# Mirrored gather-buffer order for odd tiles, with the end-of-tile hand-over on the tensor engine reworked to match

A Trainium2 kernel in raw Bass, reviewed for correctness before it was run.

## The reference

~~~python
import numpy as np
import jax
import jax.numpy as jnp
def _softmax(x, axis=-1):
    return jax.nn.softmax(x, axis=axis)
def _gelu(x):
    return jax.nn.gelu(x, approximate=True)
def _silu(x):
    return jax.nn.silu(x)
def _sigmoid(x):
    return jax.nn.sigmoid(x)
def _layernorm(x, axis=-1, eps=1e-05):
    m = jnp.mean(x, axis=axis, keepdims=True)
    v = jnp.var(x, axis=axis, keepdims=True)
    return (x - m) / jnp.sqrt(v + eps)
def _scatter_add(tgt, idx, src, axis=0):
    return tgt.at[idx].add(src)
def _segment_sum(src, seg, n):
    return jax.ops.segment_sum(src, seg, n)
kernel_name = 'mk_adj_resnorm_d1_adj_r2_0559c7'
def setup_inputs(seed: int=0):
    np.random.seed(seed)
    _w = jnp.asarray
    def _rec_inputs():
        import jax
        import jax.numpy as jnp
        _gk = jax.random.key(seed)
        x = -0.0002928 + 1 * jax.random.normal(jax.random.fold_in(_gk, 1), (8192, 256), jnp.float32)
        _w = (1.0 + jnp.arange(8192, dtype=jnp.float32)) ** (-0.5)
        _w = _w / _w.mean()
        _pij = jnp.clip(0.000488281 * _w[:, None] * _w[None, :], 0.0, 1.0)
        _a = jax.random.uniform(jax.random.fold_in(_gk, 2), (8192, 8192)) < _pij
        adj = _a.astype(jnp.int32)
        return (x, adj)
    x, adj = _rec_inputs()
    def _L0_gnn_setup():
        import jax, jax.numpy as jnp
        import numpy as np
        EPS = 1e-08
        key = jax.random.key(seed)
        k1, k2, k3 = jax.random.split(key, 3)
        N, IN_DIM, OUT_DIM = (4096, 256, 256)
        h = jax.random.normal(k1, (N, IN_DIM), dtype=jnp.float32)
        adj = jax.random.randint(k2, (N, N), 0, 2, dtype=jnp.int32)
        W = jax.random.normal(k3, (OUT_DIM, IN_DIM), dtype=jnp.float32) * (1.0 / np.sqrt(IN_DIM))
        return {'h': h, 'adj': adj, 'W': W}
    _L0_gnn_all = _L0_gnn_setup()
    _L0_gnn_in = {k: v for k, v in _L0_gnn_all.items() if k in ('W',)}
    del _L0_gnn_all
    return {'x': x, 'adj': adj, 'L0_gnn_W': _L0_gnn_in['W']}
def reference(x, adj, L0_gnn_W):
    import jax
    import jax.numpy as jnp
    def _L0_gnn_ref(h, adj, W):
        import jax, jax.numpy as jnp
        import numpy as np
        EPS = 1e-08
        Wh = h @ W.T
        N = Wh.shape[0]
        norms = jnp.linalg.norm(Wh, axis=1, keepdims=True)
        sim = Wh @ Wh.T / (norms * norms.T + EPS)
        mask = (adj > 0) | jnp.eye(N, dtype=bool)
        sim_masked = jnp.where(mask, sim, -jnp.inf)
        alpha = jax.nn.softmax(sim_masked, axis=1)
        return alpha @ Wh
    x = _layernorm(x + _L0_gnn_ref(x, adj, L0_gnn_W), axis=-1)
    return x
_drawn_inputs = setup_inputs
def setup_inputs(seed=0):
    import zlib
    import numpy as np
    out = dict(_drawn_inputs(seed))
    spreads = {}
    factors = {}
    for name, (base, spread) in spreads.items():
        noise = np.random.default_rng([zlib.crc32(name.encode()), seed]).standard_normal(out[name].shape)
        drawn = base * np.exp(spread * noise) if base else spread * noise
        out[name] = jnp.asarray(drawn.astype(out[name].dtype))
    for name, factor in factors.items():
        out[name] = (out[name] * factor).astype(out[name].dtype)
    return out
~~~

## The kernel before

This version passed the check below.

~~~python
from contextlib import ExitStack
import numpy as np
import concourse.bass as bass
from concourse import mybir
F32 = mybir.dt.float32
F32R = mybir.dt.float32r
BF16 = mybir.dt.bfloat16
I32 = mybir.dt.int32
U32 = mybir.dt.uint32
ALU = mybir.AluOpType
ACT = mybir.ActivationFunctionType
AX = mybir.AxisListType
P = 128
N = 8192
D = 256
KD = D // P
NT = N // P
NQ = 8
QC = N // NQ
QB = QC // P
BITS = 16
G = P // BITS
RND = 8
PAIRS = 8
TW = D + 2
ONE, RN = D, D + 1
P0 = 8
XR = 4
RING = 8
EPS_LN = 1e-5
TINY = 1e-36
EPS_SIM = 1e-8
FAR = 2.0
FLOOR = -3e20
PLENTY = NT * (N // P // 2) + 1
MASKED = -1e30
C_ID, C_BLK, C_PACK, C_LANE = 0, P, P + NT, P + NT + G
C_HALF, C_TINY, C_EPS, C_F = C_LANE + 1, C_LANE + 2, C_LANE + 3, C_LANE + 4
I_BIT, I_DIAG, I_N = 0, BITS, BITS + G
def build(nc, xT, x, adj, wT, cf, ci, out):
    table = nc.dram_tensor("table", (N, TW), F32).ap()
    inverse = nc.dram_tensor("inverse", (1, N), F32).ap()
    ctx = ExitStack()
    with ctx:
        def sb(name, shape, dt):
            return ctx.enter_context(nc.sbuf_tensor(name, shape, dt))
        def sem(name):
            return ctx.enter_context(nc.semaphore(name))
        whT = sb("whT", [P, KD, N], F32)
        adj_sb = sb("adj_sb", [P, 2 * NQ - 1, QC], I32)
        mask = sb("mask", [P, NQ, QC], BF16)
        bias = sb("bias", [P, 2, N], BF16)
        gat = sb("gat", [P, PAIRS, 2, TW], F32)
        gT = sb("gT", [P, 2, KD, 2, P], F32)
        prob = sb("prob", [P, 2, 2, P], F32)
        own = sb("own", [P, G], I32)
        keys = sb("keys", [P, G, NT], F32)
        base = sb("base", [P, NT], F32)
        used = sb("used", [P, NT], F32)
        small = sb("small", [P, 3], F32)
        most = sb("most", [1, 3], I32)
        topb = sb("topb", [P, RND], F32)
        topk = sb("topk", [P, G, RND], F32)
        topi = sb("topi", [P, G, RND], I32)
        bits = sb("bits", [P, RND, G, BITS], I32)
        rows = sb("rows", [P, 2, NT], U32)
        rows_now = sb("rows_now", [P, PAIRS, 2], U32)
        xyz = sb("xyz", [P, 4, D], F32)
        stats = sb("stats", [P, 6], F32)
        mv = sb("mv", [P, 2, 2], F32)
        rstd = sb("rstd", [P, 2, 2], F32)
        cf_sb = sb("cf_sb", [P, C_F], F32)
        ci_sb = sb("ci_sb", [P, I_N], I32)
        idb = sb("idb", [P, P], BF16)
        idr = sb("idr", [P, P], F32R)
        packw = sb("packw", [P, G], BF16)
        zeros = sb("zeros", [P, P], BF16)
        wT_sb = mask[:, :, :].rearrange("p q c -> p (q c)").bitcast(F32)[:, 0:KD * D].rearrange("p (k o) -> p k o", k=KD)
        den, count = small[:, 0:2], small[:, 2:3]
        ident = idr[:, :].bitcast(F32)
        x_ring = xyz[:, :, :].rearrange("p r (k n) -> p r k n", k=KD)
        unit = prob[:, :, :, :].rearrange("p a b c -> p a (b c)")
        tab = bias[:, 1, :].bitcast(F32)[:, 0:RING * TW].rearrange("p (r w) -> p r w", r=RING)
        r_row = cf_sb[:, C_ID:C_ID + P]
        factor = bits[:, 0:1, :, :].rearrange("p s g k -> p (s g k)").bitcast(F32)
        junk = gT[:, 0, 0, :, :].rearrange("p b c -> p (b c)")
        ssq, ssg = gT[:, 1, 0, 0, 0:P0], gT[:, 1, 0, 0, P0:2 * P0]
        def bank(name):
            return ctx.enter_context(nc.psum_tensor(name, [P, 512], F32))
        words_ps = [bank("words0"), bank("words1")]
        gT_ps = [bank("gT0"), bank("gT1")]
        s_ps = [bank("s0"), bank("s1")]
        o_ps = [bank("o0"), bank("o1")]
        consts_in = sem("consts_in")
        consts_ready = sem("consts_ready")
        x_in = [sem(f"x_in{k}") for k in range(XR // 2)]
        wh_done = sem("wh_done")
        tab_copied = sem("tab_copied")
        ss_ready = sem("ss_ready")
        r_ready = sem("r_ready")
        unit_ready = sem("unit_ready")
        unitT_done = sem("unitT_done")
        unitT_saved = sem("unitT_saved")
        tab_stored = [sem(f"tab_stored{k}") for k in range(RING // 2)]
        table_ready = sem("table_ready")
        adj_in = [[sem(f"adj_in{a}{q}") for q in range(NQ)] for a in range(2)]
        conv_done = sem("conv_done")
        packed = sem("packed")
        count_ready = sem("count_ready")
        words_read = sem("words_read")
        countT_done = sem("countT_done")
        sel_done = sem("sel_done")
        g_ready = [sem(f"g_ready{k}") for k in range(PAIRS)]
        g_free = [sem(f"g_free{k}") for k in range(PAIRS)]
        gT_done = sem("gT_done")
        gT_saved = sem("gT_saved")
        s_done = sem("s_done")
        prob_ready = sem("prob_ready")
        tile_done = sem("tile_done")
        r_kept = sem("r_kept")
        far_ready = sem("far_ready")
        inverse_in = sem("inverse_in")
        farT_done = sem("farT_done")
        mode_ready = sem("mode_ready")
        row_in = sem("row_in")
        row_used = sem("row_used")
        corrected = sem("corrected")
        res_in = [sem("res_in0"), sem("res_in1")]
        y_read = sem("y_read")
        var_ready = sem("var_ready")
        rstd_ready = sem("rstd_ready")
        z_ready = sem("z_ready")
        stored = [sem("stored0"), sem("stored1")]
        dve_step = sem("dve_step")
        pool_step = sem("pool_step")
        def pairs_of(eng, a, tile_no):
            selected = eng.snap(tile_no)
            eng.wait_ge(consts_in, 48)
            eng.wait_ge(sel_done, selected)
            top = eng.value_load(most[0:1, a:a + 1], min_val=1, max_val=NT)
            eng.reg_add(tile_no, tile_no, 1)
            return eng.snap((top + 1) >> 1)
        def wait(eng, s, value):
            if not isinstance(value, int) or value > 0:
                eng.wait_ge(s, value)
        def tiles(eng, body):
            for t in range(3):
                body(t, t % 2)
            with eng.Fori(0, (NT - 6) // 2) as i:
                body(2 * i + 3, 1)
                body(2 * i + 4, 0)
            for t in range(NT - 3, NT):
                body(t, t % 2)
        def buffer(a, b):
            return (b + a * PAIRS // 2) % PAIRS
        def pass_of(r):
            return nc.s_assert_within(r, 0, NT // (2 * PAIRS) - 1, skip_runtime_bounds_check_because="a lane has 64 columns")
        def ring(t):
            return xyz[:, t % 4, :] if isinstance(t, int) else xyz[:, bass.ds(t & 3, 1), :].rearrange("p r d -> p (r d)")
        def adj_part(a, q):
            return adj_sb[:, 2 * NQ - 2 if q == NQ - 1 else a * (NQ - 1) + q, :]
        def half(t):
            return t // 2 if isinstance(t, int) else (t >> 1)
        block = ctx.enter_context(nc.Block())
        @block.sync
        def _(sp):
            sp.dma_start(cf_sb[:, :], cf).then_inc(consts_in, 16)
            sp.dma_start(ci_sb[:, :], ci).then_inc(consts_in, 16)
            sp.dma_start(wT_sb[:, :, :], wT.rearrange("(k p) o -> p k o", p=P)).then_inc(consts_in, 16)
            def load_adj(t, a, q):
                used = NQ * t + q + 1 - (NQ if q == NQ - 1 else 2 * NQ)
                before = 16 * (half(t) + (1 if q >= 2 else a))
                if not isinstance(t, int):
                    used, before = sp.snap(used), sp.snap(before)
                    sp.wait_ge(consts_in, 48)
                wait(sp, conv_done, used)
                if not isinstance(t, int) or t >= 2:
                    sp.wait_ge(adj_in[a if q >= 2 else 1 - a][(q - 2) % NQ], before)
                sp.dma_start(adj_part(a, q), adj[bass.ds(t * P, P), q * QC:(q + 1) * QC]).then_inc(adj_in[a][q], 16)
            def project(i, load):
                for k in range(0, P0, 2):
                    m = P0 * i + k
                    wait(sp, wh_done, m - 2)
                    sp.dma_start(x_ring[:, k % XR:k % XR + 2, :, :].rearrange("p a k n -> p a (k n)"),
                                 xT[m:m + 2, :, :, :].rearrange("a p k n -> p a (k n)")).then_inc(x_in[k % XR // 2], 16)
                    if m >= 4:
                        store(m - 4)
                    if k % 4 == 2 and m < NT - 2:
                        load(k // 4)
            def store(m):
                sp.wait_ge(r_ready, m + 2)
                k = m % RING
                sp.dma_start(table[m * P:(m + 2) * P, :].rearrange("(a p) w -> p a w", p=P), tab[:, k:k + 2, :]).then_inc(tab_stored[k // 2], 16)
            for i in range(P0):
                project(i, lambda h: load_adj(i // 4, i // 4, i % 4 * 2 + h))
            for m in (NT - 4, NT - 2):
                store(m)
            for k in range(RING // 2):
                sp.wait_ge(tab_stored[k], 16 * NT // RING)
            sp.sem_inc(table_ready, 1)
            place = sp.alloc_register("place")
            def load_res(t, a):
                gone = 16 * half(t - 2)
                if isinstance(t, int):
                    to = ring(t)
                else:
                    sp.reg_mov(place, t & 3)
                    at = nc.s_assert_within(sp.snap(place), 0, 3, skip_runtime_bounds_check_because="two bits")
                    to = xyz[:, bass.ds(at, 1), :].rearrange("p r d -> p (r d)")
                wait(sp, y_read, t - 1)
                if not isinstance(t, int) or t >= 4:
                    sp.wait_ge(stored[a], gone)
                sp.dma_start(to, x[bass.ds(t * P, P), :]).then_inc(res_in[a], 16)
            def store_out(t, a):
                sp.wait_ge(z_ready, t + 1)
                sp.dma_start(out[bass.ds(t * P, P), :], ring(t)).then_inc(stored[a], 16)
            load_adj(1, 1, NQ - 1)
            for t in range(2, 8):
                for q in range(NQ):
                    load_adj(t, t % 2, q)
                if t >= 4:
                    load_res(t - 4, t % 2)
            with sp.Fori(4, NT // 2) as i:
                for a in range(2):
                    store_out(2 * i + a - 8, a)
                    for q in range(NQ):
                        load_adj(2 * i + a, a, q)
                    load_res(2 * i + a - 4, a)
            for t in range(NT, NT + 8):
                store_out(t - 8, t % 2)
                if t < NT + 4:
                    load_res(t - 4, t % 2)
            for a in range(2):
                sp.wait_ge(stored[a], 16 * NT // 2)
        @block.gpsimd
        def _(pool):
            pool.memset(gat[:, :, :, :], 0.0).then_inc(consts_ready, 1)
            pool.memset(tab[:, :, ONE:ONE + 1], 1.0).then_inc(pool_step, 1)
            pool.memset(zeros[:, :], 0.0).then_inc(consts_ready, 1)
            def project(i):
                for k in range(P0):
                    m = P0 * i + k
                    pool.sem_clear(pool_step)
                    pool.wait_ge(ss_ready, m + 1)
                    pool.tensor_tensor(ssg[:, k:k + 1], ssq[:, k:k + 1], cf_sb[:, C_TINY:C_TINY + 1], ALU.add).then_inc(pool_step, 1)
                    pool.wait_ge(pool_step, 1)
                    pool.tensor_tensor(tab[:, k % RING, RN:RN + 1], ssg[:, k:k + 1], cf_sb[:, C_HALF:C_HALF + 1], ALU.pow).then_inc(r_ready, 1)
            pool.wait_ge(pool_step, 1)
            pool.wait_ge(consts_in, 48)
            project(0)
            with pool.Fori(1, P0) as i:
                project(i)
            pool.wait_ge(table_ready, 1)
            tile_no = pool.alloc_register("tile_no")
            pool.reg_mov(tile_no, 1)
            uses = [pool.alloc_register(f"uses{k}") for k in range(PAIRS)]
            for u in uses:
                pool.reg_mov(u, 1)
            def gather(a, r, b):
                k = buffer(a, b)
                pool.sem_clear(pool_step)
                pool.wait_ge(g_free[k], pool.snap(uses[k]))
                pool.tensor_copy(rows_now[:, k, :], rows[:, a, bass.ds((r * PAIRS + b) * 2, 2)]).then_inc(pool_step, 1)
                pool.wait_ge(pool_step, 1)
                for s in range(2):
                    pool.indirect_dma_start(
                        out=gat[:, k, s, :], out_offset=None, in_=table,
                        in_offset=bass.IndirectOffsetOnAxis(ap=rows_now[:, k, s:s + 1], axis=0),
                        bounds_check=N - 1, oob_is_err=False).then_inc(g_ready[k], 16)
                pool.reg_add(uses[k], uses[k], 1)
            def inverse_dev(t, a):
                pool.sem_clear(pool_step)
                pool.wait_ge(var_ready, t + 1)
                pool.tensor_tensor(rstd[:, a, 0:1], mv[:, a, 1:2], cf_sb[:, C_EPS:C_EPS + 1], ALU.add).then_inc(pool_step, 1)
                pool.wait_ge(pool_step, 1)
                pool.tensor_tensor(rstd[:, a, 1:2], rstd[:, a, 0:1], cf_sb[:, C_HALF:C_HALF + 1], ALU.pow).then_inc(rstd_ready, 1)
            pool.wait_ge(mode_ready, 1)
            slow = pool.value_load(most[0:1, 2:3], min_val=0, max_val=1)
            with pool.If(slow > 0):
                pool.dma_start(inverse[0:1, :].rearrange("o (n w) -> (o n) w", w=1), table[:, RN:RN + 1], allow_slow_non_contiguous=True).then_inc(inverse_in, 16)
                pool.wait_ge(inverse_in, 16)
            def load_row(t):
                wait(pool, row_used, t)
                pool.dma_start(r_row, inverse[0:1, bass.ds(t * P, P)].broadcast_to([P, P])).then_inc(row_in, 16)
            def tile(t, a):
                if not isinstance(t, int) or t >= 3:
                    inverse_dev(t - 3, 1 - a)
                pairs = pairs_of(pool, a, tile_no)
                with pool.If(slow > 0):
                    load_row(t)
                def step(r, b):
                    with pool.If(r * PAIRS + b < pairs):
                        gather(a, r, b)
                        if b + 1 < PAIRS:
                            step(r, b + 1)
                with pool.Fori(0, (pairs + (PAIRS - 1)) >> 3) as r:
                    r = pass_of(r)
                    gather(a, r, 0)
                    step(r, 1)
            tiles(pool, tile)
            for t in range(NT - 3, NT):
                inverse_dev(t, t % 2)
        @block.vector
        def _(dve):
            step = [0]
            def restart():
                dve.sem_clear(dve_step)
                step[0] = 0
            def then(ins):
                step[0] += 1
                ins.then_inc(dve_step, 1)
                dve.wait_ge(dve_step, step[0])
            dve.wait_ge(consts_in, 48)
            dve.tensor_copy(idb[:, :], cf_sb[:, C_ID:C_ID + P]).then_inc(consts_ready, 1)
            dve.tensor_copy(idr[:, :], cf_sb[:, C_ID:C_ID + P]).then_inc(consts_ready, 1)
            dve.tensor_copy(packw[:, :], cf_sb[:, C_PACK:C_PACK + G]).then_inc(consts_ready, 1)
            def normalise(m, k):
                dve.wait_ge(r_ready, m + 1)
                wait(dve, unitT_done, m - 1)
                dve.tensor_scalar(unit[:, k % 2, :], tab[:, k, 0:D], tab[:, k, RN:RN + 1], None, ALU.mult).then_inc(unit_ready, 1)
                dve.tensor_copy(base[:, bass.ds(m, 1)], tab[:, k, RN:RN + 1]).then_inc(r_kept, 1)
            def project(i):
                for k in range(P0):
                    m = P0 * i + k
                    dve.wait_ge(wh_done, m + 1)
                    wait(dve, tab_stored[k // 2], 16 * i)
                    dve.tensor_copy(tab[:, k, 0:D], s_ps[k % 2][:, 0:D]).then_inc(tab_copied, 1)
                    if not isinstance(m, int) or m >= 2:
                        normalise(m - 2, (k - 2) % P0)
            project(0)
            with dve.Fori(1, P0) as i:
                project(i)
            for m in range(NT - 2, NT):
                normalise(m, m % P0)
            def select_round(a, r):
                dve.max(topb[:, :], base[:, :])
                for g in range(G):
                    last = dve.max(topk[:, g, :], keys[:, g, :])
                then(last)
                dve.tensor_scalar(rows[:, a, bass.ds(r * RND, RND)], topb[:, :], -1.0 / 512, cf_sb[:, C_LANE:C_LANE + 1], ALU.mult, ALU.add)
                then(dve.tensor_copy(topi[:, :, :], topk[:, :, :]))
                then(dve.tensor_tensor(bits[:, :, :, :],
                                       topi[:, :, :].rearrange("p g (s o) -> p s g o", o=1).broadcast_to([P, RND, G, BITS]),
                                       ci_sb[:, I_BIT:I_BIT + BITS].rearrange("p (u v k) -> p u v k", u=1, v=1).broadcast_to([P, RND, G, BITS]),
                                       ALU.bitwise_and))
                then(dve.tensor_scalar(bias[:, a, bass.ds(r * RND * P, RND * P)], bits[:, :, :, :].rearrange("p s g k -> p (s g k)"),
                                       0.0, MASKED, ALU.is_equal, ALU.mult))
            def convert(t, a):
                for q in range(NQ):
                    dve.wait_ge(adj_in[a][q], 16 * (half(t) + 1))
                    wait(dve, packed, NQ * t + q + 1 - NQ)
                    dve.tensor_scalar(mask[:, q, :], adj_part(a, q), 0, None, ALU.is_gt).then_inc(conv_done, 1)
            def make_keys(t, a):
                restart()
                dve.wait_ge(packed, NQ * t + NQ)
                by_block = words_ps[a][:, :].rearrange("p (b g) -> p b g", g=G)
                dve.tensor_copy(own[:, :], words_ps[a][:, bass.ds(t * G, G)])
                then(dve.tensor_reduce(used[:, :], by_block, AX.X, ALU.max))
                here = used[:, bass.ds(t, 1)]
                dve.tensor_tensor(own[:, :], own[:, :], ci_sb[:, I_DIAG:I_DIAG + G], ALU.bitwise_or)
                then(dve.tensor_scalar(here, here, 1.0, None, ALU.add))
                then(dve.tensor_scalar(base[:, :], used[:, :], 0.0, None, ALU.is_gt))
                dve.tensor_reduce(count[:, :], base[:, :], AX.X, ALU.add).then_inc(count_ready, 1)
                then(dve.tensor_tensor(base[:, :], base[:, :], cf_sb[:, C_BLK:C_BLK + NT], ALU.mult))
                then(dve.tensor_tensor(keys[:, :, :], words_ps[a][:, :].rearrange("p (b g) -> p g b", g=G),
                                       base[:, :].rearrange("p (o b) -> p o b", o=1).broadcast_to([P, G, NT]), ALU.add))
                dve.sem_inc(words_read, 1)
                then(dve.tensor_scalar(keys[:, :, bass.ds(t, 1)].rearrange("p g o -> p (g o)"), own[:, :], base[:, bass.ds(t, 1)], None, ALU.add))
            def select(t, a):
                restart()
                if isinstance(t, int) and t == 1:
                    dve.wait_ge(table_ready, 1)
                wait(dve, tile_done, t - 1)
                dve.wait_ge(countT_done, t + 1)
                dve.tensor_reduce(most[0:1, a:a + 1], words_ps[a][0:1, 0:P], AX.X, ALU.max).then_inc(dve_step, 1)
                step[0] += 1
                select_round(a, 0)
                top = dve.value_load(most[0:1, a:a + 1], min_val=1, max_val=NT)
                with dve.If(top > RND):
                    with dve.Fori(1, (top + (RND - 1)) >> 3) as r:
                        r = nc.s_assert_within(r, 1, NT // RND - 1, skip_runtime_bounds_check_because="a lane has 64 columns")
                        restart()
                        then(dve.scalar_tensor_tensor(keys[:, :, :], base[:, :].rearrange("p (o b) -> p o b", o=1).broadcast_to([P, G, NT]),
                                                      topb[:, RND - 1:RND], keys[:, :, :], ALU.is_lt, ALU.mult))
                        then(dve.scalar_tensor_tensor(base[:, :], base[:, :], topb[:, RND - 1:RND], base[:, :], ALU.is_lt, ALU.mult))
                        select_round(a, r)
                dve.sem_inc(sel_done, 1)
            def residual(t, a):
                restart()
                dve.wait_ge(tile_done, t + 1)
                dve.wait_ge(res_in[a], 16 * (half(t) + 1))
                then(dve.reciprocal(den[:, a:a + 1], o_ps[a][:, ONE:ONE + 1]))
                then(dve.scalar_tensor_tensor(ring(t), o_ps[a][:, 0:D], den[:, a:a + 1], ring(t), ALU.mult, ALU.add))
                dve.sem_inc(y_read, 1)
                then(dve.bn_stats(stats[:, :], ring(t)))
                dve.bn_aggr(mv[:, a, :], stats[:, :]).then_inc(var_ready, 1)
            def scale_rows(t, a):
                dve.wait_ge(rstd_ready, t + 1)
                wait(dve, stored[a], 16 * half(t))
                dve.tensor_scalar(ring(t), ring(t), mv[:, a, 0:1], rstd[:, a, 1:2], ALU.subtract, ALU.mult).then_inc(z_ready, 1)
            seen = dve.alloc_register("seen")
            dve.reg_mov(seen, 2)
            row_loads = dve.alloc_register("row_loads")
            dve.reg_mov(row_loads, 16)
            def correct(t, a):
                with dve.If(slow > 0):
                    restart()
                    loaded = dve.snap(row_loads)
                    dve.wait_ge(consts_in, 48)
                    dve.wait_ge(row_in, loaded)
                    top = dve.value_load(most[0:1, a:a + 1], min_val=1, max_val=NT)
                    pairs = dve.snap((top + 1) >> 1)
                    dve.reg_add(row_loads, row_loads, 16)
                    def one(j, b):
                        k = (j + a * (PAIRS // 2)) & (PAIRS - 1)
                        restart()
                        dve.wait_ge(s_done, dve.snap(seen))
                        for s in range(2):
                            r_j = gat[:, bass.ds(k, 1), s, RN:RN + 1].rearrange("p o w -> p (o w)")
                            ps = s_ps[b][:, s * P:(s + 1) * P]
                            then(dve.tensor_scalar(factor, r_row, r_j, None, ALU.mult))
                            then(dve.tensor_scalar(factor, factor, EPS_SIM, 1.0, ALU.mult, ALU.add))
                            then(dve.reciprocal(factor, factor))
                            then(dve.tensor_tensor(factor, ps, factor, ALU.mult))
                            then(dve.tensor_scalar(ps, factor, FLOOR, None, ALU.max))
                        dve.sem_inc(corrected, 1)
                        dve.reg_add(seen, seen, 1)
                    with dve.Fori(0, (pairs + 1) >> 1) as r:
                        r = nc.s_assert_within(r, 0, NT // 4 - 1, skip_runtime_bounds_check_because="a lane has 64 columns")
                        one(2 * r, 0)
                        with dve.If(2 * r + 1 < pairs):
                            one(2 * r + 1, 1)
                    dve.sem_inc(row_used, 1)
            def tile(t, a):
                select(t, a)
                if not isinstance(t, int) or t >= 1:
                    correct(t - 1, 1 - a)
                if not isinstance(t, int) or t >= 4:
                    scale_rows(t - 4, a)
                if not isinstance(t, int) or t >= 2:
                    residual(t - 2, a)
                if not isinstance(t, int) or t + 1 < NT:
                    make_keys(t + 1, 1 - a)
                if not isinstance(t, int) or t + 2 < NT:
                    convert(t + 2, a)
            restart()
            dve.wait_ge(r_kept, NT)
            then(dve.tensor_reduce(count[:, :], base[:, :], AX.X, ALU.max))
            dve.sem_inc(far_ready, 1)
            convert(0, 0)
            dve.wait_ge(farT_done, 1)
            then(dve.tensor_reduce(den[0:1, 0:1], o_ps[0][0:1, 0:P], AX.X, ALU.max))
            then(dve.tensor_scalar(most[0:1, 2:3], den[0:1, 0:1], FAR, None, ALU.is_gt))
            slow = dve.value_load(most[0:1, 2:3], min_val=0, max_val=1)
            dve.sem_inc(mode_ready, 1)
            dve.sem_inc(corrected, 1)
            with dve.If(slow == 0):
                dve.sem_inc(corrected, PLENTY)
            make_keys(0, 0)
            convert(1, 1)
            for t in range(4):
                tile(t, t % 2)
            with dve.Fori(2, NT // 2 - 1) as i:
                tile(2 * i, 0)
                tile(2 * i + 1, 1)
            for t in range(NT - 2, NT):
                tile(t, t % 2)
            correct(NT - 1, (NT - 1) % 2)
            for t in range(NT, NT + 4):
                scale_rows(t - 4, t % 2)
                if t < NT + 2:
                    residual(t - 2, t % 2)
        @block.scalar
        def _(act):
            def save_unitT(m, k):
                act.wait_ge(unitT_done, m + 1)
                act.activation(whT[:, :, bass.ds(m * P, P)], gT_ps[k % 2][:, 0:D].rearrange("p (k n) -> p k n", k=KD), ACT.Copy).then_inc(unitT_saved, 1)
            def project(i):
                for k in range(P0):
                    m = P0 * i + k
                    act.wait_ge(tab_copied, m + 1)
                    wait(act, ss_ready, m)
                    wait(act, r_ready, m - P0 + 1)
                    act.activation(junk, tab[:, k, 0:D], ACT.Square, accum_out=ssq[:, k:k + 1]).then_inc(ss_ready, 1)
                    if not isinstance(m, int) or m >= 3:
                        save_unitT(m - 3, (k - 3) % P0)
            project(0)
            with act.Fori(1, P0) as i:
                project(i)
            for m in range(NT - 3, NT):
                save_unitT(m, m % P0)
            act.wait_ge(r_ready, NT)
            pair = act.alloc_register("pair")
            act.reg_mov(pair, 1)
            tile_no = act.alloc_register("tile_no")
            act.reg_mov(tile_no, 1)
            act.activation(junk[0:1, 0:1], junk[0:1, 0:1], ACT.Copy).then_inc(prob_ready, 1)
            act.wait_ge(prob_ready, 1)
            def save_gT(b):
                act.wait_ge(gT_done, act.snap(pair))
                act.activation(gT[:, b % 2, :, :, :].rearrange("p k s n -> p (k s n)"), gT_ps[b % 2][:, :], ACT.Copy).then_inc(gT_saved, 1)
            def exps(a, b):
                act.wait_ge(s_done, act.snap(pair))
                act.wait_ge(corrected, act.snap(pair))
                for s in range(2):
                    last = act.activation(prob[:, b % 2, s, :], s_ps[b % 2][:, s * P:(s + 1) * P], ACT.Exp, scale=gat[:, buffer(a, b), s, RN:RN + 1])
                last.then_inc(prob_ready, 1)
            def tile(t, a):
                pairs = pairs_of(act, a, tile_no)
                def step(r, b):
                    with act.If(r * PAIRS + b < pairs):
                        save_gT(b)
                        exps(a, b - 1)
                        act.reg_add(pair, pair, 1)
                        if b + 1 < PAIRS:
                            step(r, b + 1)
                        else:
                            with act.If(r * PAIRS + PAIRS == pairs):
                                exps(a, b)
                    with act.Else():
                        exps(a, b - 1)
                with act.Fori(0, (pairs + (PAIRS - 1)) >> 3) as r:
                    with act.If(r > 0):
                        save_gT(0)
                        exps(a, PAIRS - 1)
                    with act.Else():
                        save_gT(0)
                    act.reg_add(pair, pair, 1)
                    step(r, 1)
            for t in range(2):
                tile(t, t % 2)
            with act.Fori(1, NT // 2) as i:
                tile(2 * i, 0)
                tile(2 * i + 1, 1)
        @block.tensor
        def _(pe):
            pe.wait_ge(consts_in, 48)
            pe.wait_ge(consts_ready, 5)
            def unitT(m, k):
                pe.wait_ge(unit_ready, m + 1)
                wait(pe, unitT_saved, m - 1)
                for h in range(KD):
                    last = pe.transpose(gT_ps[k % 2][:, h * P:(h + 1) * P], unit[:, k % 2, h * P:(h + 1) * P], ident)
                last.then_inc(unitT_done, 1)
            def project(i):
                for k in range(P0):
                    m = P0 * i + k
                    pe.wait_ge(x_in[k % XR // 2], 16 * (2 * i + k // XR + 1))
                    wait(pe, tab_copied, m - 1)
                    for h in range(KD):
                        last = pe.matmul(s_ps[k % 2][:, 0:D], x_ring[:, k % XR, h, :], wT_sb[:, h, :], start=(h == 0), stop=(h == KD - 1))
                    last.then_inc(wh_done, 1)
                    if not isinstance(m, int) or m >= 3:
                        unitT(m - 3, (k - 3) % P0)
            project(0)
            with pe.Fori(1, P0) as i:
                project(i)
            for m in range(NT - 3, NT):
                unitT(m, m % P0)
            pe.wait_ge(unitT_saved, NT)
            for k in range(PAIRS):
                pe.matmul(o_ps[0][:, k:k + 1], zeros[:, :], zeros[:, 0:1], start=True, stop=True).then_inc(g_free[k], 1)
            pe.matmul(o_ps[0][:, PAIRS:PAIRS + 1], zeros[:, :], zeros[:, 0:1], start=True, stop=True).then_inc(s_done, 1)
            pe.wait_ge(far_ready, 1)
            pe.matmul(o_ps[0][0:1, 0:P], count[:, :], ident, start=True, stop=True).then_inc(farT_done, 1)
            pair = pe.alloc_register("pair")
            landed = [pe.alloc_register(f"landed{k}") for k in range(PAIRS)]
            pe.reg_mov(pair, 0)
            tile_no = pe.alloc_register("tile_no")
            pe.reg_mov(tile_no, 1)
            for u in landed:
                pe.reg_mov(u, 32)
            def transposes(a, b):
                k = buffer(a, b)
                pe.wait_ge(g_ready[k], pe.snap(landed[k]))
                for s in range(2):
                    for h in range(KD):
                        last = pe.transpose(gT_ps[b % 2][:, (2 * h + s) * P:(2 * h + s + 1) * P].bitcast(F32R),
                                            gat[:, k, s, h * P:(h + 1) * P].bitcast(F32R), idr[:, :])
                last.then_inc(gT_done, 1)
                pe.reg_add(landed[k], landed[k], 32)
            def products(t, a, r, b, n):
                pe.wait_ge(gT_saved, n)
                ps = s_ps[b % 2]
                pe.matmul(ps[:, 0:2 * P], idb[:, :], bias[:, a, bass.ds((r * PAIRS + b) * 2 * P, 2 * P)], start=True, stop=False, skip_group_check=True)
                for s in range(2):
                    for h in range(KD):
                        last = pe.matmul(ps[:, s * P:(s + 1) * P], gT[:, b % 2, h, s, :], whT[:, h, bass.ds(t * P, P)],
                                         start=False, stop=(h == KD - 1), skip_group_check=True)
                last.then_inc(s_done, 1)
            def add_up(a, b, n):
                pe.wait_ge(prob_ready, n)
                for s in range(2):
                    last = pe.matmul(o_ps[a][:, 0:D + 1], prob[:, b % 2, s, :], gat[:, buffer(a, b), s, 0:D + 1], start=False, stop=False, skip_group_check=True)
                last.then_inc(g_free[buffer(a, b)], 1)
            def attend(t, a, pairs):
                wait(pe, y_read, t - 1)
                pe.matmul(o_ps[a][:, 0:D + 2], zeros[:, :], zeros[:, 0:1].broadcast_to([P, D + 2]), start=True, stop=False, skip_group_check=True)
                def finish(r, b):
                    more = not isinstance(t, int) or t + 1 < NT
                    held = buffer(1 - a, 0) in (buffer(a, b), buffer(a, b - 1))
                    products(t, a, r, b, pe.snap(pair))
                    if more and not held:
                        transposes(1 - a, 0)
                    if b >= 1:
                        add_up(a, b - 1, pe.snap(pair))
                    else:
                        with pe.If(pairs > 1):
                            add_up(a, PAIRS - 1, pe.snap(pair))
                    add_up(a, b, pe.snap(pair) + 1)
                    if more and held:
                        transposes(1 - a, 0)
                    pe.reg_add(pair, pair, 1)
                def step(r, b):
                    with pe.If(r * PAIRS + b < pairs):
                        products(t, a, r, b - 1, pe.snap(pair))
                        transposes(a, b)
                        if b >= 2:
                            add_up(a, b - 2, pe.snap(pair))
                        else:
                            with pe.If(r > 0):
                                add_up(a, PAIRS - 1, pe.snap(pair))
                        pe.reg_add(pair, pair, 1)
                        if b + 1 < PAIRS:
                            step(r, b + 1)
                        else:
                            with pe.If(r * PAIRS + PAIRS == pairs):
                                finish(r, b)
                    with pe.Else():
                        finish(r, b - 1)
                with pe.Fori(0, (pairs + (PAIRS - 1)) >> 3) as r:
                    r = pass_of(r)
                    with pe.If(r > 0):
                        products(t, a, pass_of(r - 1), PAIRS - 1, pe.snap(pair))
                        transposes(a, 0)
                        add_up(a, PAIRS - 2, pe.snap(pair))
                        pe.reg_add(pair, pair, 1)
                    step(r, 1)
                pe.matmul(o_ps[a][:, D:D + 2], zeros[:, :], zeros[:, 0:2], start=False, stop=True, skip_group_check=True).then_inc(tile_done, 1)
            def pack(t, a):
                for q in range(NQ):
                    pe.wait_ge(conv_done, NQ * t + q + 1)
                    for b in range(QB):
                        at = (q * QB + b) * G
                        last = pe.matmul(words_ps[a][:, at:at + G], mask[:, q, b * P:(b + 1) * P], packw[:, :], start=True, stop=True)
                    last.then_inc(packed, 1)
            def transpose_count(t, a):
                pe.wait_ge(count_ready, t + 1)
                pe.wait_ge(words_read, t + 1)
                pe.matmul(words_ps[a][0:1, 0:P], count[:, :], ident, start=True, stop=True).then_inc(countT_done, 1)
            def tile(t, a):
                if not isinstance(t, int) or t + 1 < NT:
                    transpose_count(t + 1, 1 - a)
                pairs = pairs_of(pe, a, tile_no)
                if not isinstance(t, int) or t + 2 < NT:
                    pack(t + 2, a)
                attend(t, a, pairs)
            pack(0, 0)
            transpose_count(0, 0)
            pack(1, 1)
            transposes(0, 0)
            pe.reg_add(pair, pair, 1)
            tiles(pe, tile)
def kernel(x, adj, L0_gnn_W):
    from concourse import bacc
    from concourse.bass_utils import run_bass_kernel_spmd
    cf = np.zeros((P, C_F), np.float32)
    lane = np.arange(P)
    cf[:, C_ID:C_ID + P] = np.eye(P)
    cf[:, C_BLK:C_BLK + NT] = (NT - np.arange(NT)) * 65536.0
    cf[lane, C_PACK + lane // BITS] = 2.0 ** (lane % BITS)
    cf[:, C_LANE] = N + lane
    cf[:, C_HALF], cf[:, C_TINY], cf[:, C_EPS] = -0.5, TINY, EPS_LN
    ci = np.zeros((P, I_N), np.int32)
    ci[:, I_BIT:I_BIT + BITS] = 1 << np.arange(BITS)
    ci[lane, I_DIAG + lane // BITS] = 1 << (lane % BITS)
    x, adj, w = np.asarray(x), np.asarray(adj), np.asarray(L0_gnn_W)
    arrays = {
        "xT": np.ascontiguousarray(x.reshape(NT, P, KD, P).transpose(0, 3, 2, 1)),
        "x": np.ascontiguousarray(x),
        "adj": np.ascontiguousarray(adj),
        "wT": np.ascontiguousarray(w.T),
        "cf": cf,
        "ci": ci,
    }
    nc = bacc.Bacc("TRN2", target_bir_lowering=False, num_devices=1)
    args = [nc.dram_tensor(n, a.shape, mybir.dt.from_np(a.dtype), kind="ExternalInput").ap() for n, a in arrays.items()]
    out = nc.dram_tensor("out", (N, D), F32, kind="ExternalOutput").ap()
    build(nc, *args, out)
    return run_bass_kernel_spmd(nc, [arrays], core_ids=[0]).results[0]["out"]
~~~

## The change

The eight gather buffers are now used in ascending order by even tiles and in descending order by odd tiles, instead of odd tiles starting four slots further on. A tile then starts on the buffer that its predecessor reaches last, so short tiles leave the next tile's first buffers free and gathers can run further ahead. The first transposes of the next tile are held back only where its first buffer is the one the last pair still occupies. The closing matmul that signals `tile_done` moves into `finish`, directly after the last `add_up`, so the vector engine can start on the residual before any held transposes.

~~~diff
--- before.py
+++ after.py
@@ -151,9 +151,9 @@
                 body(2 * i + 4, 0)
             for t in range(NT - 3, NT):
                 body(t, t % 2)
         def buffer(a, b):
-            return (b + a * PAIRS // 2) % PAIRS
+            return PAIRS - 1 - b if a else b
         def pass_of(r):
             return nc.s_assert_within(r, 0, NT // (2 * PAIRS) - 1, skip_runtime_bounds_check_because="a lane has 64 columns")
         def ring(t):
             return xyz[:, t % 4, :] if isinstance(t, int) else xyz[:, bass.ds(t & 3, 1), :].rearrange("p r d -> p (r d)")
@@ -411,9 +411,9 @@
                     top = dve.value_load(most[0:1, a:a + 1], min_val=1, max_val=NT)
                     pairs = dve.snap((top + 1) >> 1)
                     dve.reg_add(row_loads, row_loads, 16)
                     def one(j, b):
-                        k = (j + a * (PAIRS // 2)) & (PAIRS - 1)
+                        k = PAIRS - 1 - (j & (PAIRS - 1)) if a else j & (PAIRS - 1)
                         restart()
                         dve.wait_ge(s_done, dve.snap(seen))
                         for s in range(2):
                             r_j = gat[:, bass.ds(k, 1), s, RN:RN + 1].rearrange("p o w -> p (o w)")
@@ -597,9 +597,9 @@
                 wait(pe, y_read, t - 1)
                 pe.matmul(o_ps[a][:, 0:D + 2], zeros[:, :], zeros[:, 0:1].broadcast_to([P, D + 2]), start=True, stop=False, skip_group_check=True)
                 def finish(r, b):
                     more = not isinstance(t, int) or t + 1 < NT
-                    held = buffer(1 - a, 0) in (buffer(a, b), buffer(a, b - 1))
+                    held = buffer(1 - a, 0) == buffer(a, b)
                     products(t, a, r, b, pe.snap(pair))
                     if more and not held:
                         transposes(1 - a, 0)
                     if b >= 1:
@@ -607,8 +607,9 @@
                     else:
                         with pe.If(pairs > 1):
                             add_up(a, PAIRS - 1, pe.snap(pair))
                     add_up(a, b, pe.snap(pair) + 1)
+                    pe.matmul(o_ps[a][:, D:D + 2], zeros[:, :], zeros[:, 0:2], start=False, stop=True, skip_group_check=True).then_inc(tile_done, 1)
                     if more and held:
                         transposes(1 - a, 0)
                     pe.reg_add(pair, pair, 1)
                 def step(r, b):
@@ -635,9 +636,8 @@
                         transposes(a, 0)
                         add_up(a, PAIRS - 2, pe.snap(pair))
                         pe.reg_add(pair, pair, 1)
                     step(r, 1)
-                pe.matmul(o_ps[a][:, D:D + 2], zeros[:, :], zeros[:, 0:2], start=False, stop=True, skip_group_check=True).then_inc(tile_done, 1)
             def pack(t, a):
                 for q in range(NQ):
                     pe.wait_ge(conv_done, NQ * t + q + 1)
                     for b in range(QB):
~~~

## The check

The check is the build for the chip, then a run in the instruction-level simulator with its race detector on. The run must end, and the outputs must be finite and agree with the reference within bounds. The ways it can end:

A. it passes
B. a data race: two accesses to the same memory (SBUF, PSUM or DRAM) that nothing orders, a PSUM bank conflict among them
C. a semaphore race: a wait that different increments can meet, or an increment or clear that is not ordered with a wait and can change what the wait sees
D. deadlock or hang: instructions wait on each other for ever, whether the build finds the cycle, the simulator stops, or the run times out
E. NaN or inf turns up in an output or on the way
F. wrong values: finite, but they differ from the reference by more than the check allows
G. a read of memory that was never written or still holds another tile's data, or an access out of bounds
H. the build refuses the kernel: no space, an operand or instruction that the hardware rules do not allow, or a check of the builder such as low-precision accumulation
I. the chip stops the program with an error

## The review, before the run

**Least trusted: `held` in `finish`, when the last pair has b = 0 in a later round.** The PE issues in order. With `held` false, `transposes(1 - a, 0)` runs before the pending `add_up` calls. It waits on `g_ready[buffer(1-a,0)]`. The Pool issues that gather only after `pool.wait_ge(g_free[k], pool.snap(uses[k]))`, so every earlier `add_up` on that buffer must already have been issued.

The next tile's first buffer is 7 after an even tile and 0 after an odd one. Both equal `buffer(a, 7)`. The buffers not yet freed on entry to `finish` are:
- b = 1..6: slots b-1 and b. Neither is slot 7, so transposing early is safe.
- b = 7: `held` is true and the transposes follow both `add_up` calls. Safe.
- b = 0, r = 0 (one pair): only slot 0 is pending. Safe.
- b = 0, r > 0 (pairs = 9, 17, 25): slot 7 of the previous round is pending. It is freed by `with pe.If(pairs > 1): add_up(a, PAIRS - 1, ...)`, which stands after the early transposes.

In that last case `held` compares buffer 7 with buffer 0 and is false. The PE waits for a gather into buffer 7. The Pool waits for `g_free[7]`, which the PE would raise a few instructions later. Neither can move. The old rotation put the next tile's first buffer at slot 4, so the pending slot 7 never mattered.

**Does the data reach 9 or 17 pairs?** `pairs = (top+1)>>1`, where `top` is the largest number of used blocks over 128 lanes. The edge probability is about 1.016/sqrt(ij) with 1-based indices. Per-lane counts over the union of a tile's 128 rows are roughly:
- tile 0: mean 21.7, deviation 3.6, maximum near 31. 33 or 34 (17 pairs) has a chance near 0.18.
- tile 1: mean 11.7, deviation 2.9, maximum near 19–20. 17 or 18 (9 pairs) near 0.18.
- tile 2: mean 9.5, deviation 2.6, maximum near 16–17. 17 or 18 near 0.5.
- tile 3: mean 8.4, deviation 2.5. Near 0.15. Later tiles add a few percent.

At least one such tile appears with a chance near 0.73. None of them is the last tile, so `more` is true. One hit stops the run.

**`tile_done` count.** `finish` runs once per tile: either in the `Else` of the first failing `step`, or under `r*PAIRS + PAIRS == pairs`. Non-final rounds take neither path. There is one increment per tile, as before.

**`o_ps[a]`.** The closing matmul follows the last `add_up`, and only `gT_ps` is written after it in `finish`. `residual` waits for `tile_done`, and reuse of the bank waits for `y_read`. Safe.

**`bias`, `rows`, `most`.** `select(t)` waits for `tile_done >= t-1`. All products of tile t-2 precede its closing matmul, so the earlier signal releases nothing still in use.

**`gT_ps`, `gT`, `s_ps`.** Early transposes write `gT_ps[0]` after `products` has waited for `gT_saved`. The next tile's `products` follow the `prob_ready` waits of both `add_up` calls. Unchanged and safe.

**`gat`, `rows_now`.** Pool, ACT and PE all use the same static `buffer`. The initial `g_free` increment and `uses` starting at 1 still agree, and `landed` advances by 32 per use. No overwrite in flight.

**`correct`.** `k = PAIRS - 1 - (j & (PAIRS - 1))` mirrors `buffer` and stays in 0..7. The branch does not run here: norms of Wh are near 16, so the inverse is far below `FAR = 2.0`. It is still built, and an integer minus a register expression is new in this kernel, which leaves a small build risk.

**Numerics.** Order of sums and operand types are unchanged, so results match if the run ends.

Chances: A 0.22, B 0.02, C 0.01, D 0.69, E 0.01, F 0.01, G 0.01, H 0.03, I 0.00.

Forecast: D.

## The result

The version deadlocked.

~~~text
DeadlockException: Deadlock detected!
simulate(): machine quiescent with 14 timeline(s) still parked — deadlock:
  core 0 I-12724: parked on SemWait { wait: SyncWait { sync_type: semaphore, id: 153, ant_name: Some("g_free7"), wait_mode: sem_ge_reg, wait_value: None, wait_reg: Some("Pool_Pool_uses7_snap_1556") }, receive_overhead_ns: 8 }
  core 0 I-349: parked on SemWait { wait: SyncWait { sync_type: semaphore, id: 132, ant_name: Some("conv_done"), wait_mode: sem_ge_imm, wait_value: Some(56), wait_reg: None }, receive_overhead_ns: 0 }
  core 0 I-3955: parked on SemWait { wait: SyncWait { sync_type: semaphore, id: 158, ant_name: Some("tile_done"), wait_mode: sem_ge_reg, wait_value: None, wait_reg: Some("DVE_tmp_3951") }, receive_overhead_ns: 11 }
  core 0 I-6259: parked on SemWait { wait: SyncWait { sync_type: semaphore, id: 154, ant_name: Some("gT_done"), wait_mode: sem_ge_reg, wait_value: None, wait_reg: Some("Activation_Activation_pair_snap_6256") }, receive_overhead_ns: 8 }
  core 0 I-6260: parked on DeviceAcquire { device: Engine { engine: Activation, component: WAIT_STAGE }, role: OTHER, parts: DeviceParts { mask: 65535, mode: 0 } }
  core 0 I-8978: parked on DeviceAcquire { device: Engine { engine: PE, component: WAIT_STAGE }, role: OTHER, parts: DeviceParts { mask: 65535, mode: 0 } }
  core 0 I-8978: parked on SemWait { wait: SyncWait { sync_type: semaphore, id: 145, ant_name: Some("g_ready7"), wait_mode: sem_ge_reg, wait_value: None, wait_reg: Some("PE_PE_landed7_snap_8975") }, receive_overhead_ns: 29 }
  core 0 I-8979: parked on DeviceAcquire { device: Engine { engine: PE, component: WAIT_STAGE }, role: OTHER, parts: DeviceParts { mask: 65535, mode: 0 } }
  core 0 I-8980: parked on DeviceAcquire { device: Engine { engine: PE, component: WAIT_STAGE }, role: OTHER, parts: DeviceParts { mask: 65535, mode: 0 } }
  core 0 I-8981: parked on DeviceAcquire { device: Engine { engine: PE, component: WAIT_STAGE }, role: OTHER, parts: DeviceParts { mask: 65535, mode: 0 } }
  core 0 I-8982: parked on DeviceAcquire { device: Engine { engine: PE, component: WAIT_STAGE }, role: OTHER, parts: DeviceParts { mask: 65535, mode: 0 } }
  Core 0: PE waits for PL, PL waits for PE.
  The program has branches, so an instruction said to be still to come may never run.
  Core 0: PE is stuck at I-8978 (Matmult, kernel.py:578): g_ready7 (Sem145) is 128 and must be >= 160. PL I-1573 (DMACopy, kernel.py:266) would add 16, but comes 3 instructions after I-12724, where PL is stuck; 9 more instructions would add to it.
[cut]
~~~

## The repair

A later version passed the same check. Against the failing version:

~~~diff
--- before.py
+++ after.py
@@ -600,13 +600,13 @@
                     more = not isinstance(t, int) or t + 1 < NT
                     held = buffer(1 - a, 0) == buffer(a, b)
                     products(t, a, r, b, pe.snap(pair))
-                    if more and not held:
-                        transposes(1 - a, 0)
                     if b >= 1:
                         add_up(a, b - 1, pe.snap(pair))
                     else:
                         with pe.If(pairs > 1):
                             add_up(a, PAIRS - 1, pe.snap(pair))
+                    if more and not held:
+                        transposes(1 - a, 0)
                     add_up(a, b, pe.snap(pair) + 1)
                     pe.matmul(o_ps[a][:, D:D + 2], zeros[:, :], zeros[:, 0:2], start=False, stop=True, skip_group_check=True).then_inc(tile_done, 1)
                     if more and held:
~~~

## Which parts matter

Each of these was run through the same check:

- only the part of the repair at lines 603 to 604 (from `if more and not held:`) of the failing version: deadlocked, as before
- only the part of the repair at lines 610 to 610 (from `add_up(a, b, pe.snap(pair) + 1)`) of the failing version: deadlocked, as before

## Why

The fault is the order inside `finish`, together with the new buffer map. With `return PAIRS - 1 - b if a else b`, the next tile's first buffer is the current tile's slot b = 7: buffer 7 after an even tile, buffer 0 after an odd one.

When the last pair has b = 0 in a round r > 0, two buffers are still unreleased: slot 0 of this round and slot 7 of the previous one. `held = buffer(1 - a, 0) == buffer(a, b)` compares only with slot 0 and is false, so the early branch is taken.

Code order on the PE:
- `transposes(1 - a, 0)`, which waits on `g_ready[k]`;
- then `add_up(a, PAIRS - 1, pe.snap(pair))`, which raises `g_free` for that same buffer.

Code order on the Pool, in `gather`:
- `pool.wait_ge(g_free[k], pool.snap(uses[k]))`;
- then the `indirect_dma_start` calls that raise `g_ready[k]`.

Each engine's wait stands before the increment the other needs, so neither moves. The tool says the same: "PE waits for PL, PL waits for PE", with "g_ready7 (Sem145) is 128 and must be >= 160". `landed` starts at 32 and grows by 32 per use, so four fills of buffer 7 have landed and the PE wants the fifth. The Pool refuses that fill until the fourth is released.

The other parked waits place the tile.
- `conv_done` >= 56 as an immediate is `load_adj(7, 1, 7)` on SP: 8*7 + 7 + 1 - 8 = 56. The vector engine has therefore not finished `convert(6, 0)`, which belongs to its tile 4.
- Its `tile_done` wait is on a register, so it is inside the Fori, whose first trip starts with tile 4. Both `tile_done` waits of that tile ask for 3.
- `residual(1)` in tile 3 already needed 2, so `tile_done` is 2 and tile 2 is not closed.

Within tile 2, `step` asks for buffer 7 at slot 7 only, and by then the PE has issued the release of that buffer's previous use. Here the Pool still waits for that release, for the same fifth fill, so the PE's wait on buffer 7 before that close is tile 2's hand-over to tile 3. The held branch stands after the closing matmul, so this is the early branch. Among early cases, buffer 7 is unreleased only at b = 0, r > 0. ACT, waiting on `gT_done`, and the vector engine only follow.

The repair moves `if more and not held:` and its transposes below the `if b >= 1` / `else` block, and keeps them before `add_up(a, b, pe.snap(pair) + 1)`. Slot 7 is then released before the PE waits for its refill. Slot 0, still open, is not the buffer wanted. For b = 1..6 the wanted buffer was already free, and b = 7 still takes the held branch. This is a cure: the circular order is gone.

Both parts are needed, and the runs of the parts show it.
- Deletion alone deadlocked. By the code, the next tile's first `gT_done` increment is then missing, so `products` waits on `gT_saved` for ever.
- Insertion alone deadlocked. The early call is still there, and a second call would also ask for one fill too many.

The messages of those two runs are not shown.

The moved `tile_done` matmul and the change of `k` in `correct` have nothing to do with the fault; the repair leaves both alone. Restoring `buffer(a, b - 1)` to `held`, as the older test had it, would not break the cycle: the new map has dropped `% PAIRS`, so at b = 0 it gives -1 or 8, which equals no buffer. Comparing with `buffer(a, (b - 1) % PAIRS)` should break it. Neither was run.

The evidence does not print `pairs` for tile 2. It must leave remainder 1 when divided by 8 and exceed 8. Nine fits, but the four fills alone do not exclude 17 or 25.

## On a chip

It would hang a chip too. Both waits are ordinary semaphore waits in program order, and the page "TensorE: Matmul & The Clock Gate" of the Trainium skill says that matmuls start and complete in program order, with only weight loads pulled ahead, so the later `add_up` could not overtake the blocked transposes. No chip run is shown.

## The review in hindsight

The review was right, and its cause is the one the run shows. The deciding step was to list, for each possible last b, which buffers are unreleased on entry to `finish`, and to treat b = 0 with r = 0 and with r > 0 separately. That exposed slot 7 of the previous round, which `held` never compares.

The second step was to ask whether the data reaches such a pair count, since an input that never gives 9, 17 or 25 pairs would not have met this cycle. It rated tile 2 the likeliest, near 0.5, and the parked waits place the stop in tile 2. The run does not print the pair count, so the estimate itself is only consistent with the result.

The closing of the other suspicions (`tile_done` count, `o_ps`, `bias`, `gat`) is not contradicted: the repaired version passed with those lines unchanged. The build risk named for `PAIRS - 1 - (j & (PAIRS - 1))` did not come about, since the kernel built and ran.

## What to carry to other kernels

When the map from pairs to ring buffers changes, list for every possible last step which buffers are still unreleased, with the wrap-around case (first slot of a later round) on its own. Any early request for a refill must stand after the release of that same buffer on the in-order engine that issues both. A condition that compares only the current slot misses the previous one across the wrap. Check also whether the input's counts reach the case, because one hit stops the whole run.
